# A change to a kernel

A Trainium2 kernel in raw Bass. Each change is traced through the code before it is run; then its result is given, and at the end why.

## The inputs

The reference program's inputs, by name, type and shape:

~~~text
x: float32 [128, 32, 512]
cond_512: float32 [128, 64]
L0_cond_weights: float32 [4, 32, 32, 3]
L0_cond_biases: float32 [4, 32]
L0_cond_mod_w: float32 [4, 32, 64]
L0_cond_mod_b: float32 [4, 32]
L0_ffn_W: float32 [512, 512]
L0_ffn_bias: float32 [512]
L0_ffn_A: float32 [16, 16, 512]
L0_ffn_Bf: float32 [16, 512, 16]
L0_ffn_coeffs: float32 [16]
L0_ffn_scales: float32 [16]
L1_cond_weights: float32 [4, 32, 32, 3]
L1_cond_biases: float32 [4, 32]
L1_cond_mod_w: float32 [4, 32, 64]
L1_cond_mod_b: float32 [4, 32]
L1_ffn_W_base: float32 [512, 512]
L1_ffn_b_base: float32 [512]
L1_ffn_W_router: float32 [8, 512]
L1_ffn_lora_A: float32 [8, 16, 512]
L1_ffn_lora_B: float32 [8, 512, 16]
L2_cond_weights: float32 [4, 32, 32, 3]
L2_cond_biases: float32 [4, 32]
L2_cond_mod_w: float32 [4, 32, 64]
L2_cond_mod_b: float32 [4, 32]
L2_ffn_gate: float32 [8, 16]
L2_ffn_kernel: float32 [512, 512]
L2_ffn_bias: float32 [512]
L2_ffn_lora_A: float32 [16, 32, 512]
L2_ffn_lora_B: float32 [16, 512, 32]
L2_ffn_lora_A_shared: float32 [32, 512]
L2_ffn_lora_B_shared: float32 [512, 32]
L3_cond_weights: float32 [4, 32, 32, 3]
L3_cond_biases: float32 [4, 32]
L3_cond_mod_w: float32 [4, 32, 64]
L3_cond_mod_b: float32 [4, 32]
L3_ffn_W_up: float32 [512, 512]
L3_ffn_gate_w: float32 [4, 512]
L3_ffn_expert_bias: float32 [4]
L3_ffn_lora_A: float32 [4, 8, 512]
L3_ffn_lora_B: float32 [4, 512, 8]
~~~

## The kernel

This version passes the check below. Parts that the changes do not touch are left out, as marked.

~~~python
from contextlib import ExitStack
import numpy as np
import concourse.bass as bass
from concourse import mybir
SAMPLES, CH, LEN = 128, 32, 512
LAYERS, CONVS, TAPS, STYLE = 4, 4, 3, 64
P = 128
ROWS = P // CH
GROUP = ROWS * ROWS
GROUPS = SAMPLES // GROUP
ITERS = GROUPS // 2
KB = LEN // P
HALO = LEN + 2
E1, R1 = 8, 16
R2 = 32
E3, R3 = 4, 8
SCALE = 1.0 / float(np.sqrt(CH * TAPS ** 2))
EPS = 1e-08
Z1 = E1 * R1 + 2 * E1
Z23 = 2 * R2
LORA1_SCALE = 2.0
LOWEST = -3.0e38
F32 = mybir.dt.float32
F32R = mybir.dt.float32r
PASSES = ((0, 0), (0, 1), (1, 0))
ALU = mybir.AluOpType
ACT = mybir.ActivationFunctionType
AX = mybir.AxisListType
T_A, T_A2, T_B, T_B2, T_S = 0, CONVS, CONVS + 1, CONVS + 2, CONVS + 4
T_E = T_S + 1
KINDS = T_E + 4
GF = 2 * ROWS
RAW, TAPS_V, GHOSTS = 2 * TAPS - 1, 2 * TAPS + 2, 2
PAIRS_V = ((3, 0), (1, 1), (5, -1))
PAD = 2
ON_ACT, ON_DVE = (0, 2), (1, 3)
DOWN = (
    ((0, 0),), ((0, 1), (1, 1), (2, 0)), ((1, 0), (2, 1)),
    ((0, 1), (1, 0)), ((0, 0), (1, 1), (2, 1)), ((2, 0),),
)
DOWN_FACTORS = (0.125, 0.375)
def product_tiles(pe, banks, keep, l):
    for s, at, first, count in (*((t, CH * t, 0, TAPS) for t in range(TAPS)),
                                (TAPS, RAW * CH, TAPS - 1, 1), (TAPS + 1, (RAW + 1) * CH, 0, 1)):
        for d in range(ROWS):
            for r in range(ROWS):
                rows, c = slice(CH * r, CH * (r + 1)), (r + d) % ROWS
                last = pe.matmul(banks[r][CH * c:CH * (c + 1), at:at + count * CH], keep["up"][rows, l, s],
                                 keep["w2s"][rows, (r + c) % ROWS, first * CH:(first + count) * CH],
                                 start=(s == 0), stop=True, skip_group_check=True)
    return last
def conv0_tiles(pe, banks, keep, l):
    for t in range(TAPS):
        for d in range(ROWS):
            for r in range(ROWS):
                rows, c = slice(CH * r, CH * (r + 1)), (r + d) % ROWS
                last = pe.matmul(banks[r][CH * c:CH * (c + 1)], keep["cw"][rows, 0, l, t],
                                 keep["xs"][rows, (r + c) % ROWS, t:t + LEN],
                                 start=(t == 0), stop=(t == TAPS - 1), skip_group_check=True)
    return last
def conv2_tiles(pe, banks, keep, u):
    steps = [(tap, 2, 0, PAD + shift, LEN, 0) for tap, shift in PAIRS_V]
    steps += [(TAPS_V, 1, 0, PAD, 1, 0), (TAPS_V + 1, 1, 1, PAD + LEN - 1, 1, LEN - 1)]
    steps += [(0, 1, 1, PAD + 2, LEN, 0), (TAPS_V - 1, 1, 0, PAD - 2, LEN, 0)]
    for i, (tap, count, parity, start, length, at) in enumerate(steps):
        for d in range(2):
            for r in range(ROWS):
# ... lines 68 to 73 left out
    return last
def down_tiles(pe, banks, keep, l, u):
    for t in range(TAPS):
        for d in range(ROWS):
            for h in range(2):
                rows, c = slice(2 * CH * h, 2 * CH * (h + 1)), (2 * h + d) % ROWS
                a = (2 * u + h - c) % ROWS
                last = pe.matmul(banks[2 * u + h][CH * a:CH * (a + 1)], keep["down"][rows, l, t],
                                 keep["y2"][u][rows, c, t:t + LEN],
                                 start=(t == 0), stop=(t == TAPS - 1), skip_group_check=True)
    return last
def setup_program(nc, ctx, io, keep, scratch):
    def sb(name, shape, dt=F32):
        return ctx.enter_context(nc.sbuf_tensor(name, shape, dt))
    def sem(name):
        return ctx.enter_context(nc.semaphore(name))
    LK = LAYERS * CONVS
    GR = GROUPS * ROWS
# ... lines 92 to 99 left out
    SIDES = (0, 1, 3, 2, 2)
# ... lines 101 to 106 left out
    BIASES = LAYERS * 3 * 2 * GR
# ... lines 108 to 112 left out
    DN = LAYERS * TAPS * CH
# ... lines 114 to 137 left out
    bank_a, bank_b = keep["bank_a"], keep["bank_b"]
# ... lines 139 to 148 left out
    mod_done, mod_ready, square_ready, var_done, var_ready, root_ready, chain, a_ready, table_ready = (
        sem(n) for n in ("mod_done", "mod_ready", "square_ready", "var_done", "var_ready",
                         "root_ready", "chain", "a_ready", "table_ready"))
# ... lines 152 to 171 left out
    def column(kind, r):
        return table[:, 0, 0, kind, r:r + 1]
    with nc.Block() as block:
        @block.sync
        def _(sp):
            for name, dst, src in (
                ("cond", cond[:], io["cond"]), ("cond_v", cond_v[:], io["cond_v"]), ("mod_w", mod_w[:], io["mod_w"]), ("mod_b", mod_b[:], io["mod_b"]),
                ("cw", cw[:], io["cw"]), ("conv_b", conv_b[:], io["conv_b"]),
            ):
                sp.dma_start(dst, src).then_inc(loaded[name], 16)
            for b in range(ROWS):
                sp.dma_start(keep["x_in"][:, b], io["x"][0][:, b]).then_inc(keep["x_loaded"][b], 16)
            for name, dst, src in (("coeffs", coeffs[:], io["coeffs"]), ("scales", scales[:], io["scales"]),
                                   ("b0", b0, io["b0"]), ("a0", a0, io["a0"])):
                sp.dma_start(dst, src).then_inc(loaded[name], 16)
            sp.wait_ge(square_ready, 1)
            sp.wait_ge(scale_ready, 1)
            for name, dst, src in (("a1", a1, io["a1"][:, :, 0:P]), ("b1", b1, io["b1"])):
                sp.dma_start(dst, src).then_inc(loaded[name], 16)
            sp.wait_ge(keep["c0_done"], 1)
            for name, dst, src in (("ob", keep["ob"][:], io["ob"]), ("w0", w0[:], io["w"][:, 0]), ("w2", w2[:], io["w"][:, 2]), ("b2", b2[:], io["b2"]), ("a2", a2[:], io["a2"])):
                sp.dma_start(dst, src).then_inc(loaded[name], 16)
            sp.wait_ge(keep["xb_ready"], ROWS)
            for b in range(ROWS):
                sp.dma_start(keep["x_in"][:, b], io["x"][1][:, b]).then_inc(keep["x_loaded"][b], 16)
            sp.wait_ge(w2_ready, KB)
            sp.dma_start(scratch["w2"], w2[:]).then_inc(w2_out, 16)
            for name, eff, i, done, out in (("b2", b2eff, 0, b2_hi, b2_out), ("b2", b2eff, 1, b2_lo, b2_out),
                                            ("a2", a2eff, 0, a2_hi, keep["a2_out"]),
                                            ("a2", a2eff, 1, a2_lo, keep["a2_out"])):
                sp.wait_ge(done, 2)
                for h in range(2):
                    sp.dma_start(scratch[name][i, 4 * h:4 * h + 4].rearrange("b r n -> (b r) n"),
                                 eff[i][:, h].bitcast(F32)).then_inc(out[2 * i + h], 16)
            for s in b2_out:
                sp.wait_ge(s, 16)
            sp.wait_ge(w2_out, 16)
        @block.scalar
        def _(act):
# ... lines 211 to 227 left out
            for dst, src in (
                (keep["ident"][:], io["ident"]), (keep["iota"][:], io["iota"]),
                (keep["eb3"][:], io["eb3"]), (keep["cb3"][:], io["cb3"]),
            ):
                act.dma_start(dst, src).then_inc(kept, 16)
                n += 1
            act.wait_ge(var_ready, 1)
            a.activation(root[:], var[:], ACT.Sqrt).then_inc(root_ready, 1)
            def products(n):
                act.wait_ge(keep["pr_done"], n + 1)
                if n:
                    act.wait_ge(keep["wv_ready"], n)
                for r in range(ROWS):
                    a.activation(raw_v[:, r, 1:RAW + 1].rearrange("p k o -> p (k o)"), bank_a[r][:, 0:RAW * CH],
                                 ACT.Copy).then_inc(keep["raw_ready"], 1)
                    a.activation(wv[:, r, TAPS_V:].rearrange("p k o -> p (k o)"),
                                 bank_a[r][:, RAW * CH:(RAW + GHOSTS) * CH], ACT.Copy).then_inc(keep["ghosts_ready"], 1)
            def evacuate_2(u):
                scale, bank = (T_A + 2, T_A2)[u], (bank_b, bank_a)[u]
                act.wait_ge(keep["c2_done"], u + 1)
                for r in ON_ACT:
                    a.activation(y2[u][:, r, 1:LEN + 1], bank[r][:], ACT.Identity, bias=column(T_B2 + u, r),
                                 scale=column(scale, r)).then_inc(keep["y2_act"], 1)
            products(0)
            act.wait_ge(keep["c0_done"], 1)
            act.wait_ge(a_ready, 1)
            for r in ON_ACT:
                a.activation(y0[:, r, PAD:PAD + LEN], bank_b[r][:], ACT.Identity, bias=column(T_B, r),
                             scale=column(T_A, r)).then_inc(keep["y0_act"], 1)
            act.wait_ge(bias_done, 1)
            for i in range(2):
                a.activation(bias_2[:, 2 * i:2 * i + 2].rearrange("p l k u f -> p (l k u f)"),
                             bank_a[i][:, 0:2 * 3 * 2 * GR], ACT.Copy).then_inc(bias_copied, 1)
            for p in range(KB):
                act.wait_ge(w0_done, p + 1)
                a.activation(w0_add[:, p], w0_ps[p][:], ACT.Copy).then_inc(w0_copied, 1)
            act.wait_ge(table_ready, 1)
            evacuate_2(0)
            evacuate_2(1)
            act.wait_ge(w0_ready, KB)
            for h in range(2):
                act.wait_ge(b2_done, h + 1)
                a.activation(b2eff[0][:, h], b2_ps[h][:], ACT.Copy).then_inc(b2_hi, 1)
            products(1)
            act.wait_ge(blocks, 2 * TAPS)
            for g in range(ROWS):
                rows = slice(CH * g, CH * (g + 1))
                ins = a.activation(keep["down"][rows], w_dn[rows, :, TAPS * (g % 2):TAPS * (g % 2 + 1)], ACT.Copy)
            ins.then_inc(down_ready, 1)
            for name, raw, hi, *_ in small:
                act.wait_ge(loaded[name], 16 * (len(PASSES) if name == "b3" else 1))
                a.activation(hi, raw, ACT.Copy).then_inc(small_hi, 1)
            for h in range(2):
                act.wait_ge(a2_done, h + 1)
                a.activation(a2eff[0][:, h], a2_ps[h][:], ACT.Copy).then_inc(a2_hi, 1)
            act.wait_ge(kept, 16 * n)
        @block.gpsimd
        def _(pool):
            g = nc.gpsimd
            def scaled_weights(n):
                if n:
                    pool.wait_ge(keep["pr_done"], n)
                g.tensor_tensor(w2s[:], cw[:, 2, 0].rearrange("p t o -> p (t o)").unsqueeze(1)
                                .broadcast_to((P, ROWS, TAPS * CH)),
                                table[:, 0, 0, T_A + 1, ROWS * n:ROWS * (n + 1)].unsqueeze(2)
                                .broadcast_to((P, ROWS, TAPS * CH)), ALU.mult).then_inc(keep["w2s_ready"], 1)
            def scaled_input(n):
                for b in range(ROWS):
                    pool.wait_ge(keep["x_loaded"][b], 16 * (n + 1))
                    g.tensor_tensor(xs[:, b, 1:LEN + 1], keep["x_in"][:, b],
                                    column(T_S, ROWS * n + b).broadcast_to((P, LEN)),
                                    ALU.mult).then_inc(keep["xs_ready"], 1)
            def blurred(n):
                pool.wait_ge(keep["raw_ready"], ROWS * (n + 1))
                for i, (src, dst, at) in enumerate(((raw_v, sum_v[0], 1), (sum_v[0], sum_v[1], 1), (sum_v[1], wv, 0))):
                    if i:
                        pool.wait_ge(keep["v_sums"], 2 * n + i)
                    count = RAW + 1 + i
                    ins = g.tensor_tensor(dst[:, :, at:at + count].rearrange("p r k o -> p r (k o)"),
                                          src[:, :, 0:count].rearrange("p r k o -> p r (k o)"),
                                          src[:, :, 1:count + 1].rearrange("p r k o -> p r (k o)"), ALU.add)
                    ins.then_inc(keep["v_sums"] if i < 2 else keep["wv_ready"], 1)
            pool.wait_ge(loaded["cw"], 16)
            pool.wait_ge(scale_ready, 1)
            scaled_weights(0)
            pool.wait_ge(pads_zero, 1)
            scaled_input(0)
            pool.wait_ge(loaded["coeffs"], 16)
            pool.wait_ge(loaded["scales"], 16)
            pool.wait_ge(loaded["b0"], 16)
            g.tensor_tensor(mix[:], coeffs[:], scales[:], ALU.mult).then_inc(mix_done, 1)
            pool.wait_ge(mix_done, 1)
            for kk in range(2):
                g.tensor_tensor(b0[:, kk], b0[:, kk], mix[:, kk:kk + 1].broadcast_to((P, LEN)),
                                ALU.mult).then_inc(b0_ready, 1)
            blurred(0)
            pool.wait_ge(loaded["gate"], 16)
            pool.wait_ge(loaded["delta"], 16)
            for kk in range(4):
                g.tensor_tensor(gmat[:, kk], gate_t[:, kk].unsqueeze(2).broadcast_to((P, 8, R2)),
                                delta[:].unsqueeze(1).broadcast_to((P, 8, R2)), ALU.mult).then_inc(gm_ready, 1)
            pool.wait_ge(loaded["ob"], 16)
            for b in range(ROWS):
                g.tensor_tensor(x[:, b], keep["x_in"][:, b], keep["ob"][:, 0], ALU.add).then_inc(keep["xb_ready"], 1)
            scaled_weights(1)
            pool.wait_ge(loaded["w0"], 16)
            for p in range(KB):
                pool.wait_ge(w0_copied, p + 1)
                g.tensor_tensor(w0[:, p], w0_add[:, p], w0[:, p], ALU.add).then_inc(w0_ready, 1)
            pool.wait_ge(keep["c0_done"], 1)
            scaled_input(1)
            blurred(1)
        @block.vector
        def _(dve):
            v = nc.vector
            steps = 0
            def then(ins):
                nonlocal steps
                steps += 1
                ins.then_inc(chain, 1)
                dve.wait_ge(chain, steps)
            def wide(small_, n):
                return small_.unsqueeze(2).broadcast_to((P, small_.shape[1], n))
# ... lines 351 to 373 left out
            def by_pair(t):
                return t.rearrange("p l (i c) -> p i l c", i=ITERS)
            def m(k, side):
                return by_pair(mod[:, :, k, side])
            def m_v(k, u, ls):
                return by_pair(mod_v[:, ls, k, u])
            def d(side, ls):
                return by_pair(demod[:, ls, side])
            def bias(k, ls):
                return conv_b[:, ls, k].unsqueeze(1).unsqueeze(3).broadcast_to((P, ITERS, ls.stop - ls.start, GF))
# ... lines 384 to 397 left out
            def biases_of(ls):
                for u in range(2):
                    ins = v.tensor_tensor(add[:, :, u, ls], m_v(1, u, ls), bias(2, ls), ALU.mult)
                for u, scale in ((0, T_A + 2), (1, T_A2)):
                    v.tensor_tensor(table[:, :, ls, T_B2 + u], table[:, :, ls, scale], by_pair(bias_2[:, ls, 0, u]), ALU.mult)
                    for end in range(2):
                        ins = v.tensor_tensor(table[:, :, ls, T_E + 2 * u + end], table[:, :, ls, scale],
                                              by_pair(bias_2[:, ls, 1 + end, u]), ALU.mult)
                then(ins)
                for u in range(2):
                    ins = v.tensor_tensor(table[:, :, ls, T_B2 + u], table[:, :, ls, T_B2 + u], add[:, :, u, ls], ALU.add)
                return ins
            S_SIDE = 0
# ... lines 411 to 440 left out
            dve.wait_ge(root_ready, 1)
            scales_of(LAYER_0).then_inc(a_ready, 1)
            dve.wait_ge(a_ready, 1)
            dve.wait_ge(keep["c0_done"], 1)
            for r in ON_DVE:
                v.tensor_scalar(y0[:, r, PAD:PAD + LEN], bank_b[r][:], column(T_A, r), column(T_B, r),
                                ALU.mult, ALU.add).then_inc(keep["y0_dve"], 1)
            def blocks_of(terms):
                out, (t0, f0), *rest = terms
                out = w_dn[:, :, out]
                if not rest:
                    v.tensor_copy(out, part_dn[:, :, t0, f0]).then_inc(blocks, 1)
                    return
                (t1, f1), *rest = rest
                ins = v.tensor_tensor(out, part_dn[:, :, t0, f0], part_dn[:, :, t1, f1], ALU.add)
                for t2, f2 in rest:
                    then(ins)
                    ins = v.tensor_tensor(out, out, part_dn[:, :, t2, f2], ALU.add)
                ins.then_inc(blocks, 1)
            dve.wait_ge(bias_copied, 2)
            biases_of(LAYER_0).then_inc(table_ready, 1)
            dve.wait_ge(table_ready, 1)
            for i, f in enumerate(DOWN_FACTORS):
                ins = v.tensor_scalar(part_dn[:, :, :, i], cw[:, 3], f, None, ALU.mult)
# ... lines 465 to 469 left out
            def evacuate_2(u):
                scale, bank = (T_A + 2, T_A2)[u], (bank_b, bank_a)[u]
                dve.wait_ge(keep["c2_done"], u + 1)
                for r in ON_DVE:
                    v.tensor_scalar(y2[u][:, r, 1:LEN + 1], bank[r][:], column(scale, r), column(T_B2 + u, r),
                                    ALU.mult, ALU.add).then_inc(keep["y2_dve"], 1)
                dve.wait_ge(keep["y2_dve"], 2 * u + 2)
                dve.wait_ge(keep["y2_act"], 2 * u + 2)
                ends = y2[u][:, :, 1:LEN + 1:LEN - 1]
                v.tensor_tensor(ends, ends, table[:, 0, 0, T_E + 2 * u:T_E + 2 * u + 2, 0:ROWS]
                                .rearrange("p e r -> p r e"), ALU.add).then_inc(keep["y2_ends"], 1)
            evacuate_2(0)
            for n in range(TAPS, 2 * TAPS):
# ... lines 483 to 502 left out
        def _(pe):
# ... lines 504 to 520 left out
                for i, k in enumerate(SIDES):
                    out = var_last_ps[:, l] if i == 4 else var_ps[:, l, i]
                    for r in range(ROWS):
                        rows = slice(CH * r, CH * (r + 1))
                        last = pe.matmul(out[rows], sq[rows, l, k, 0], mod_sq[rows, l, i], start=True, stop=True)
            last.then_inc(var_done, 1)
            pe.wait_ge(up_ready, 1)
            pe.wait_ge(keep["w2s_ready"], 1)
            pe.wait_ge(mod_ready, 3)
            product_tiles(pe, bank_a, keep, 0).then_inc(keep["pr_done"], 1)
            pe.wait_ge(keep["xs_ready"], ROWS)
            pe.wait_ge(pads_zero, 1)
            pe.wait_ge(var_ready, 1)
            conv0_tiles(pe, bank_b, keep, 0).then_inc(keep["c0_done"], 1)
            pe.wait_ge(bias_w_ready, 1)
            pe.wait_ge(bias_v_ready, 1)
            pe.wait_ge(keep["raw_ready"], ROWS)
            pe.wait_ge(keep["ghosts_ready"], ROWS)
            for l in range(LAYERS):
                for kind in range(3):
                    at = (l % 2 * 3 + kind) * 2 * GR
                    for r in range(ROWS):
                        rows = slice(CH * r, CH * (r + 1))
                        last = pe.matmul(bank_a[l // 2][rows, at:at + 2 * GR], bias_w[rows, l, r % 2, kind],
                                         bias_v[rows, l].rearrange("p u f -> p (u f)"), start=True, stop=True)
            last.then_inc(bias_done, 1)
# ... lines 547 to 558 left out
            pe.wait_ge(w0_copied, KB)
            conv2_tiles(pe, bank_a, keep, 1).then_inc(keep["c2_done"], 1)
            pe.wait_ge(loaded["as2"], 16)
            pe.wait_ge(loaded["bs2"], 16)
            pe.wait_ge(keep["y2_ends"], 1)
            for p in range(KB):
                pe.matmul(w2_ps[p][:], as2[:, p * P:(p + 1) * P], bs2[:], start=True, stop=True).then_inc(w2_done, 1)
            pe.wait_ge(gm_ready, 4)
            pe.wait_ge(loaded["a2"], 16)
            pe.wait_ge(loaded["b2"], 16)
            g2 = gmat[:].rearrange("p k b r -> p k (b r)")
            for banks, raw, done, added in ((b2_ps, b2, b2_done, 2), (a2_ps, a2, a2_done, KB)):
                pe.wait_ge(w2_ready, added)
                if done is a2_done:
                    pe.wait_ge(keep["w2s_ready"], 2)
                    pe.wait_ge(keep["y2_ends"], 2)
                    product_tiles(pe, bank_a, keep, 0).then_inc(keep["pr_done"], 1)
                for h in range(2):
                    for kk in range(4):
                        last = pe.matmul(banks[h][:], g2[:, kk, h * P:(h + 1) * P], raw[:, kk],
                                         start=(kk == 0), stop=(kk == 3))
                    last.then_inc(done, 1)
            pe.wait_ge(down_ready, 1)
            pe.wait_ge(keep["raw_ready"], 2 * ROWS)
            pe.wait_ge(keep["ghosts_ready"], 2 * ROWS)
            for u in range(2):
                down_tiles(pe, bank_a, keep, 0, u).then_inc(keep["dn_done"], 1)
def main_program(nc, ctx, io, keep, scratch):
    def sb(name, shape, dt=F32):
        return ctx.enter_context(nc.sbuf_tensor(name, shape, dt))
    def sem(name):
        return ctx.enter_context(nc.semaphore(name))
# ... lines 591 to 593 left out
    y2, y3 = keep["y2"], keep["y3"]
    y3t = [sb(f"y3t_{part}", [P, KB, GROUP * CH], F32R) for part in ("hi", "lo")]
    z_raw = sb("z_raw", [P, GROUP * CH])
    logits = sb("logits", [P, GROUP * CH])
# ... lines 598 to 606 left out
    bank_a, bank_b = keep["bank_a"], keep["bank_b"]
# ... lines 608 to 618 left out
    c0_done, pr_done, w2s_ready, v_sums, wv_ready, raw_ready, ghosts_ready, y0_act, y0_dve = (
        keep[n] for n in ("c0_done", "pr_done", "w2s_ready", "v_sums", "wv_ready", "raw_ready", "ghosts_ready",
                          "y0_act", "y0_dve"))
    y2_act, y2_dve, y2_ends = (keep[n] for n in ("y2_act", "y2_dve", "y2_ends"))
# ... lines 623 to 628 left out
    STEP = 2 * LAYERS
    PHASES = ITERS * STEP
    EFF = (1, 4)
    def layer(n):
        return n % STEP // 2
    def group(n):
        return 2 * (n // STEP) + n % 2
    def tiles(n, t):
        return ROWS * n + t
    def evacuated(n, t=2):
        return 2 * n + t
    USES = 5
    def use(n):
        return USES * (n // STEP) + (0, 1, 2 + n % 2, 4)[layer(n)]
    MADE = [u for u in range(USES * ITERS) if u < USES or u % USES in (2, 3)]
    MADE_IN = {(0, 1, STEP - 5, STEP - 3, STEP - 2)[u % USES] + STEP * (u // USES): u for u in MADE}
    def made(u, t):
        return KB * MADE.index(u) + t
    def loads(u):
        return sum(1 for v in range(USES, u + 1) if v % 2 == u % 2 and v not in MADE)
    def before(n, layers):
        return sum(1 for i in range(n) if layer(i) in layers)
    def biased(n, t):
        return ROWS * before(n, (0, 1, 2)) + t
    def column(n, kind, r):
        at = ROWS * (n % 2) + r
        return keep["tab"][:, n // STEP, layer(n), kind, at:at + 1]
    def columns(n, kind):
        at = ROWS * (n % 2)
        return keep["tab"][:, n // STEP, layer(n), kind, at:at + ROWS]
    with nc.Block() as block:
        @block.sync
        def _(sp):
            def load_x(G):
                for b in range(ROWS):
                    sp.dma_start(x_in[:, b], io["x"][G][:, b]).then_inc(x_loaded[b], 16)
            def load_adapters(it):
                for g in range(2):
                    for j, (i_a, i_b) in enumerate(PASSES):
                        rows = slice(R2 * j, R2 * (j + 1))
                        sp.dma_start(keep["a2s"][rows, g].bitcast(F32),
                                     scratch["a2"][i_a][2 * it + g]).then_inc(adapters_loaded, 16)
                        sp.dma_start(keep["b2s"][rows, g].bitcast(F32),
                                     scratch["b2"][i_b][2 * it + g]).then_inc(adapters_loaded, 16)
            def load_raw(l):
                src = scratch["w2"] if l == 2 else io["w"][:, l]
                sp.dma_start(w_raw[:], src).then_inc(w_raw_loaded, 16)
            def keep_weights(u, l):
                sp.wait_ge(w_lo, made(u, KB))
                for i in range(2):
                    sp.dma_start(scratch["w"][i, l], w[u % 2][i][:].bitcast(F32)).then_inc(w_kept, 16)
            def load_weights(u, l):
                for i in range(2):
                    sp.dma_start(w[u % 2][i][:].bitcast(F32), scratch["w"][i, l]).then_inc(w_loaded[u % 2], 16)
# ... lines 683 to 687 left out
            for n in range(1, PHASES + 1):
# ... lines 689 to 718 left out
                m = n - 1
                if m >= 0 and layer(m) == LAYERS - 1:
                    for b in range(ROWS):
                        sp.wait_ge(x_ready, tiles(m, b + 1))
                        sp.dma_start(io["out"][group(m)][:, b], out_tiles[b % 2][:]).then_inc(stored[b % 2], 16)
            for u in range(2):
                sp.wait_ge(stored[u], 16 * GROUPS * 2)
        @block.gpsimd
        def _(pool):
            g_ = nc.gpsimd
            def scaled_weights(n):
                pool.wait_ge(pr_done, n)
                g_.tensor_tensor(w2s[:], keep["cw"][:, 2, layer(n)].rearrange("p t o -> p (t o)").unsqueeze(1)
                                 .broadcast_to((P, ROWS, TAPS * CH)),
                                 columns(n, T_A + 1).unsqueeze(2).broadcast_to((P, ROWS, TAPS * CH)),
                                 ALU.mult).then_inc(w2s_ready, 1)
            def blurred(n):
                pool.wait_ge(raw_ready, tiles(n, ROWS))
                chain_ = ((raw_v, sum_v[0], 1), (sum_v[0], sum_v[1], 1), (sum_v[1], wv, 0))
                for i, (src, dst, at) in enumerate(chain_):
                    if i:
                        pool.wait_ge(v_sums, 2 * n + i)
                    count = RAW + 1 + i
                    ins = g_.tensor_tensor(dst[:, :, at:at + count].rearrange("p r k o -> p r (k o)"),
                                           src[:, :, 0:count].rearrange("p r k o -> p r (k o)"),
                                           src[:, :, 1:count + 1].rearrange("p r k o -> p r (k o)"), ALU.add)
                    ins.then_inc(v_sums if i < 2 else wv_ready, 1)
            for n in range(1, PHASES):
                l, g = layer(n), n % 2
                src = x[g] if l else x_in
                for b in range(ROWS if n > 1 else 0):
                    if l:
                        pool.wait_ge(x_ready, tiles(n - 2, b + 1))
                    else:
                        pool.wait_ge(x_loaded[b], 16 * (group(n) + 1))
                    pool.wait_ge(c0_done, n)
                    nc.gpsimd.tensor_tensor(xs[:, b, 1:LEN + 1], src[:, b], column(n, T_S, b).broadcast_to((P, LEN)),
                                            ALU.mult).then_inc(xs_ready, 1)
                if n - 1 in MADE_IN:
                    u = MADE_IN[n - 1]
                    raw = w_sum if u % USES in (2, 3) else w_raw
                    for k in range(KB):
                        pool.wait_ge(w_hi, made(u, k + 1))
                        nc.gpsimd.tensor_tensor(w[u % 2][1][:, k], raw[:, k], w[u % 2][0][:, k].bitcast(F32),
                                                ALU.subtract).then_inc(w_lo, 1)
                if l < LAYERS - 1:
                    for b in range(ROWS):
                        if l == 0 and n >= 2:
                            pool.wait_ge(x_ready, tiles(n - 2, b + 1))
                        nc.gpsimd.tensor_tensor(x[g][:, b], src[:, b], keep["ob"][:, l], ALU.add).then_inc(xb_ready, 1)
                if n + 1 < PHASES:
                    scaled_weights(n + 1)
                    blurred(n + 1)
        @block.scalar
        def _(act):
            a = nc.scalar
            def evacuate_0(n):
                act.wait_ge(c0_done, n + 1)
                for r in ON_ACT:
                    a.activation(y0[:, r, PAD:PAD + LEN], bank_b[r][:], ACT.Identity, bias=column(n, T_B, r), scale=column(n, T_A, r)).then_inc(y0_act, 1)
            def evacuate_2(n, u):
                scale, bank = (T_A + 2, T_A2)[u], (bank_b, bank_a)[u]
                act.wait_ge(c2_done, 2 * n + u + 1)
                for r in ON_ACT:
                    a.activation(y2[u][:, r, 1:LEN + 1], bank[r][:], ACT.Identity, bias=column(n, T_B2 + u, r), scale=column(n, scale, r)).then_inc(y2_act, 1)
            def evacuate_3(n):
                for u in range(2):
                    act.wait_ge(dn_done, 2 * n + u + 1)
                    r = ON_ACT[u]
                    a.activation(y3[:, r], bank_a[r][:], ACT.Identity, bias=keep["cb3"][:, layer(n):layer(n) + 1], scale=column(n, T_A + 3, r)).then_inc(y3_act, 1)
            def products(n):
                act.wait_ge(pr_done, n + 1)
                act.wait_ge(wv_ready, n)
                for r in range(ROWS):
                    a.activation(raw_v[:, r, 1:RAW + 1].rearrange("p k o -> p (k o)"), bank_a[r][:, 0:RAW * CH],
                                 ACT.Copy).then_inc(raw_ready, 1)
                    a.activation(wv[:, r, TAPS_V:].rearrange("p k o -> p (k o)"),
                                 bank_a[r][:, RAW * CH:(RAW + GHOSTS) * CH], ACT.Copy).then_inc(ghosts_ready, 1)
            def turned(m):
                for k in range(KB):
                    act.wait_ge(tr_done, tiles(m, k + 1))
                    a.activation(y3t[0][:, k], bank_a[k][:], ACT.Copy).then_inc(y3t_hi, 1)
            def adapter(m):
                l = layer(m)
                if l in (1, 3):
                    act.wait_ge(z_done, before(m, (1, 3)) + 1)
                if l == 1:
                    a.activation(z_raw[:], z_ps[:], ACT.Copy)
                    a.activation(logits[0:2 * E1], logit_ps[0:2 * E1], ACT.Copy).then_inc(z_raw_ready, 1)
                elif l == 3:
                    a.activation(z_raw[:], z_ps[:], ACT.Copy).then_inc(z_raw_ready, 1)
            def exponentials(m):
                if layer(m) == 1:
                    act.wait_ge(exp_in, before(m, (1,)) + 1)
                    a.activation(ex[:], r_a[:], ACT.Exp).then_inc(exp_done, 1)
            def adapter_turned(m):
                if layer(m) in (1, 3):
                    rows = E1 * R1 if layer(m) == 1 else len(PASSES) * E3 * R3
                    act.wait_ge(zt_done, before(m, (1, 3)) + 1)
                    a.activation(zt[0][0:rows], zt_ps[0:rows], ACT.Copy).then_inc(zt_hi, 1)
            def weights_hi(u):
                raw = w_raw
                if u % USES in (2, 3):
                    raw = w_sum
                    act.wait_ge(w_sum_ready, KB * (2 * (u // USES) + u % USES - 1))
                    act.wait_ge(lin_done, tiles(STEP * (u // USES) + 2 * (u % USES - 1), 0))
                    if u < USES:
                        act.wait_ge(w_kept, 32 * (u - 1))
                else:
                    if u:
                        act.wait_ge(w_raw_loaded, 16 * (u - (u == 4)))
                    if u == 4:
                        act.wait_ge(lin_done, tiles(STEP - 3, 0))
                for k in range(KB):
                    a.activation(w[u % 2][0][:, k], raw[:, k], ACT.Copy).then_inc(w_hi, 1)
            evacuate_3(0)
            weights_hi(0)
            for n in range(1, PHASES + 1):
                m, convolve = n - 1, n < PHASES
                if convolve:
                    evacuate_0(n)
                turned(m)
                if convolve:
                    evacuate_2(n, 0)
                    evacuate_2(n, 1)
                adapter(m)
                exponentials(m)
                if n + 1 < PHASES:
                    products(n + 1)
                adapter_turned(m)
                if n in MADE_IN:
                    weights_hi(MADE_IN[n])
                if convolve:
                    evacuate_3(n)
        @block.vector
        def _(dve):
            v = nc.vector
            steps = 0
            def then(ins):
                nonlocal steps
                steps += 1
                ins.then_inc(rchain, 1)
                dve.wait_ge(rchain, steps)
            def evacuate_0(n):
                dve.wait_ge(c0_done, n + 1)
                for r in ON_DVE:
                    v.tensor_scalar(y0[:, r, PAD:PAD + LEN], bank_b[r][:], column(n, T_A, r), column(n, T_B, r),
                                    ALU.mult, ALU.add).then_inc(y0_dve, 1)
            def evacuate_2(n, u):
                scale, bank = (T_A + 2, T_A2)[u], (bank_b, bank_a)[u]
                dve.wait_ge(c2_done, 2 * n + u + 1)
                for r in ON_DVE:
                    v.tensor_scalar(y2[u][:, r, 1:LEN + 1], bank[r][:], column(n, scale, r), column(n, T_B2 + u, r),
                                    ALU.mult, ALU.add).then_inc(y2_dve, 1)
                dve.wait_ge(y2_dve, tiles(n, 2 * u + 2))
                dve.wait_ge(y2_act, tiles(n, 2 * u + 2))
                ends = y2[u][:, :, 1:LEN + 1:LEN - 1]
                at = ROWS * (n % 2)
                v.tensor_tensor(ends, ends, keep["tab"][:, n // STEP, layer(n), T_E + 2 * u:T_E + 2 * u + 2, at:at + ROWS]
                                .rearrange("p e r -> p r e"), ALU.add).then_inc(y2_ends, 1)
            def evacuate_3(n):
                for u in range(2):
                    dve.wait_ge(dn_done, 2 * n + u + 1)
                    r = ON_DVE[u]
                    v.tensor_scalar(y3[:, r], bank_a[r][:], column(n, T_A + 3, r), keep["cb3"][:, layer(n):layer(n) + 1],
                                    ALU.mult, ALU.add).then_inc(y3_dve, 1)
            def turned(m):
                for k in range(KB):
                    dve.wait_ge(y3t_hi, tiles(m, k + 1))
                    v.tensor_tensor(y3t[1][:, k], bank_a[k][:], y3t[0][:, k].bitcast(F32),
                                    ALU.subtract).then_inc(y3t_ready, 1)
            def residual(m, b):
                l, g = layer(m), m % 2
                dve.wait_ge(lin_done, tiles(m, b + 1))
                if l < LAYERS - 1:
                    dve.wait_ge(xb_ready, biased(m, b + 1))
                    result = x[g][:, b]
                else:
                    result = out_tiles[b % 2][:]
                    if group(m) or b >= 2:
                        dve.wait_ge(stored[b % 2], 16 * (2 * group(m) + b // 2))
                v.tensor_tensor(result, lin_ps[b][:], x[g][:, b], ALU.add).then_inc(x_ready, 1)
            def wide(small, e):
                return small[:].unsqueeze(2).broadcast_to((P, ROWS, e))
            def best(scores, e, mask, top):
                iota = keep["iota"][:, 0:e].unsqueeze(1).broadcast_to((P, ROWS, e))
                then(v.tensor_reduce(top[:], scores, AX.X, ALU.max))
                then(v.tensor_tensor(r_b[:, :, 0:e], scores, wide(top, e), ALU.is_equal))
                then(v.tensor_tensor(r_b[:, :, 0:e], r_b[:, :, 0:e], iota, ALU.mult))
                then(v.tensor_reduce(ix[:], r_b[:, :, 0:e], AX.X, ALU.min))
                then(v.tensor_tensor(mask[:, :, 0:e], wide(ix, e), iota, ALU.is_equal))
# ... lines 910 to 947 left out
            def effective(m, half):
                if m % STEP not in EFF:
                    return
                e = 2 * (m // STEP) + EFF.index(m % STEP)
                dve.wait_ge(w_raw_loaded, 16 * (2 if m < STEP else 4))
                if e:
                    u = USES * ((e - 1) // 2) + 2 + (e - 1) % 2
                    dve.wait_ge(w_lo, made(u, KB))
                for k in (2 * half, 2 * half + 1):
                    dve.wait_ge(eff_done, KB * e + k + 1)
                    v.tensor_tensor(w_sum[:, k], bank_b[k][:], w_raw[:, k], ALU.add).then_inc(w_sum_ready, 1)
            def adapter_turned(m):
                l = layer(m)
                if l in (1, 3):
                    rows = slice(0, E1 * R1) if l == 1 else slice(2 * E3 * R3, 3 * E3 * R3)
                    dve.wait_ge(zt_hi, before(m, (1, 3)) + 1)
                    v.tensor_tensor(zt[1 if l == 1 else 0][rows], zt_ps[rows], zt[0][rows].bitcast(F32),
                                    ALU.subtract).then_inc(zt_ready, 1)
# ... lines 966 to 990 left out
        @block.tensor
        def _(pe):
            def conv0(n):
                if n >= 2:
                    pe.wait_ge(x_ready, tiles(n - 2, ROWS))
                    if (n - 2) % STEP in EFF:
                        pe.wait_ge(w_sum_ready, summed(n - 2) + KB)
                pe.wait_ge(xs_ready, tiles(n, ROWS))
                conv0_tiles(pe, bank_b, keep, layer(n)).then_inc(c0_done, 1)
            def products(n):
                pe.wait_ge(w2s_ready, n + 1)
                pe.wait_ge(y2_ends, 2 * n)
                product_tiles(pe, bank_a, keep, layer(n)).then_inc(pr_done, 1)
            def conv2(n, u):
                if u == 0:
                    pe.wait_ge(y0_act, evacuated(n))
                    pe.wait_ge(y0_dve, evacuated(n))
                    pe.wait_ge(wv_ready, n + 1)
                    pe.wait_ge(ghosts_ready, tiles(n, ROWS))
                elif n:
                    pe.wait_ge(y3t_ready, tiles(n - 1, KB))
                conv2_tiles(pe, (bank_b, bank_a)[u], keep, u).then_inc(c2_done, 1)
            def down(n, u):
                pe.wait_ge(y2_ends, 2 * n + 2)
                if n + 1 < PHASES:
                    pe.wait_ge(raw_ready, tiles(n + 1, ROWS))
                    pe.wait_ge(ghosts_ready, tiles(n + 1, ROWS))
                down_tiles(pe, bank_a, keep, layer(n), u).then_inc(dn_done, 1)
            def turn(m):
                pe.wait_ge(y3_act, evacuated(m))
                pe.wait_ge(y3_dve, evacuated(m))
                for k in range(KB):
                    for b in range(ROWS):
                        ins = pe.transpose(bank_a[k][:, P * b:P * (b + 1)], y3[:, b, P * k:P * (k + 1)], ident[:])
                    ins.then_inc(tr_done, 1)
            def adapter(m, convolve):
# ... lines 1027 to 1030 left out
                if convolve:
                    pe.wait_ge(y2_ends, 2 * (m + 1) + 1)
                else:
                    pe.wait_ge(x_ready, tiles(m - 1, ROWS))
# ... lines 1035 to 1045 left out
            def effective(m, half):
                if m % STEP not in EFF:
                    return
                g = EFF.index(m % STEP)
                pe.wait_ge(adapters_loaded, 192 * (m // STEP + 1))
                if half:
                    pe.wait_ge(x_ready, tiles(m, 2))
                for k in (2 * half, 2 * half + 1):
                    pe.matmul(bank_b[k][:], keep["a2s"][:, g, P * k:P * (k + 1)], keep["b2s"][:, g],
                              start=True, stop=True).then_inc(eff_done, 1)
            def to_tokens(m):
                l = layer(m)
                if l not in (1, 3):
                    return
                pe.wait_ge(z_raw_ready, before(m, (1, 3)) + 1)
                for t in range(ROWS):
                    tokens = slice(P * t, P * (t + 1))
                    ins = pe.transpose(z_ps[:, tokens], z_raw[:, tokens], ident[:])
                    if l == 1:
                        ins = pe.transpose(logit_ps[:, tokens], logits[:, tokens], ident[:])
                ins.then_inc(z_turned, 1)
            def adapter_turn(m):
                l = layer(m)
                if l not in (1, 3):
                    return
                rows = E1 * R1 if l == 1 else len(PASSES) * E3 * R3
                pe.wait_ge(z_ready, before(m, (1, 3)) + 1)
                for t in range(ROWS):
                    ins = pe.transpose(zt_ps[0:rows, P * t:P * (t + 1)], z[:, t, 0:rows], ident[:])
                ins.then_inc(zt_done, 1)
            def base(m, b):
                l = layer(m)
                for k in range(KB):
                    for i, (yi, wi) in enumerate(PASSES):
                        ins = pe.matmul(lin_ps[b][:], y3t[yi][:, k, P * b:P * (b + 1)], w[use(m) % 2][wi][:, k],
                                        start=(k == 0 and i == 0), stop=(k == KB - 1 and i == 2 and l in (0, 2)))
                if l in (0, 2):
                    ins.then_inc(lin_done, 1)
            def adapted(m, b):
                l = layer(m)
                if l not in (1, 3):
                    return
                tokens = slice(P * b, P * (b + 1))
                if l == 1:
                    for i, (zi, bi) in enumerate(PASSES):
                        ins = pe.matmul(lin_ps[b][:], zt[zi][:, tokens], keep["b1"][bi][:], start=False, stop=(i == 2))
                else:
                    ins = pe.matmul(lin_ps[b][:], zt[0][0:len(PASSES) * E3 * R3, tokens], keep["b3s"][:],
                                    start=False, stop=True)
                ins.then_inc(lin_done, 1)
            def weights(m, convolve):
                if convolve:
                    pe.wait_ge(y2_ends, 2 * (m + 1) + 1)
                u = use(m)
                if u in MADE:
                    pe.wait_ge(w_lo, made(u, KB))
                else:
                    pe.wait_ge(w_loaded[u % 2], 32 * loads(u))
            def linear_back(m):
                adapter_turn(m)
                base(m, 2)
                pe.wait_ge(zt_ready, before(m, (1, 3)) + 1)
                for b in range(3):
                    adapted(m, b)
                base(m, 3)
                adapted(m, 3)
            def summed(m):
                return KB * (2 * (m // STEP) + EFF.index(m % STEP))
            for n in range(1, PHASES + 1):
                m, convolve = n - 1, n < PHASES
                adapts = layer(m) in (1, 3)
                if convolve:
                    conv0(n)
# ... lines 1119 to 1121 left out
                    conv2(n, 1)
                if adapts:
                    adapter(m, convolve)
                pe.wait_ge(y3t_ready, tiles(m, KB))
                weights(m, convolve)
                base(m, 0)
                effective(m, 0)
                if adapts:
                    to_tokens(m)
                    base(m, 1)
                if n + 1 < PHASES:
                    products(n + 1)
                if adapts:
                    linear_back(m)
                else:
                    base(m, 1)
                    if m % STEP in EFF:
                        pe.wait_ge(w_sum_ready, summed(m) + 2)
                    base(m, 2)
                    base(m, 3)
                    effective(m, 1)
                if convolve:
                    down(n, 0)
                    down(n, 1)
def build(nc, io):
    with ExitStack() as ctx:
        def sb(name, shape, dt=F32):
            return ctx.enter_context(nc.sbuf_tensor(name, shape, dt))
        def pair(name, shape):
            return [sb(f"{name}_{part}", shape, F32R) for part in ("hi", "lo")]
        def ksem(name):
            return ctx.enter_context(nc.semaphore(name))
        keep = {
            **{n: ksem(n) for n in ("xs_ready", "c0_done", "pr_done", "w2s_ready", "v_sums", "wv_ready", "raw_ready",
                                    "ghosts_ready", "y0_act", "y0_dve", "c2_done", "dn_done", "xb_ready",
                                    "y2_act", "y2_dve", "y2_ends")},
            "a2_out": [ksem(f"a2_out{i}") for i in range(4)],
            "bank_a": [ctx.enter_context(nc.psum_tensor(f"bank_a{r}", [P, LEN], F32)) for r in range(ROWS)],
            "bank_b": [ctx.enter_context(nc.psum_tensor(f"bank_b{r}", [P, LEN], F32)) for r in range(ROWS)],
# ... lines 1161 to 1172 left out
            "x_loaded": [ctx.enter_context(nc.semaphore(f"x_loaded{b}")) for b in range(ROWS)],
# ... lines 1174 to 1190 left out
        scratch = {
            "w": nc.dram_tensor("w_scratch", [2, LAYERS, P, KB, LEN], F32).ap(),
            "w2": nc.dram_tensor("w2_scratch", [P, KB, LEN], F32).ap(),
            "a2": nc.dram_tensor("a2_scratch", [2, 8, R2, LEN], F32).ap(),
            "b2": nc.dram_tensor("b2_scratch", [2, 8, R2, LEN], F32).ap(),
# ... lines 1196 to 1200 left out
def host_layout(i):
    c = np.ascontiguousarray
    def rows(a):
        return c(a.reshape((KB, P) + a.shape[1:]).swapaxes(0, 1))
    def rep(a):
        return c(np.tile(a, (ROWS,) + (1,) * (a.ndim - 1)))
    def every(a):
        return c(np.tile(a[None], (P,) + (1,) * a.ndim))
# ... lines 1209 to 1215 left out
    at = np.arange(ROWS)
# ... lines 1217 to 1228 left out
    return {k: c(a) for k, a in {
# ... lines 1230 to 1242 left out
        "iota": np.tile(np.arange(8, dtype=np.float32) - 8.0, (P, 1)),
# ... lines 1244 to 1248 left out
        "delta": np.tile(np.eye(R2, dtype=np.float32), (ROWS, 1)),
# ... lines 1250 to 1256 left out
def kernel(**inputs):
    import concourse.bacc as bacc
    from concourse.bass_utils import run_bass_kernel_spmd
    arrays = host_layout({k: np.asarray(v) for k, v in inputs.items()})
    nc = bacc.Bacc("TRN2", target_bir_lowering=False, num_devices=1)
    io = {k: nc.dram_tensor(f"in_{k}", a.shape, mybir.dt.from_np(a.dtype), kind="ExternalInput").ap()
          for k, a in arrays.items()}
    io["out"] = nc.dram_tensor("out_x", arrays["x"].shape, F32, kind="ExternalOutput").ap()
    build(nc, io)
    r = run_bass_kernel_spmd(nc, [{f"in_{k}": a for k, a in arrays.items()}], core_ids=[0])
    y = r.results[0]["out_x"].reshape(GROUPS, ROWS, CH, ROWS, LEN)
    return np.ascontiguousarray(y.transpose(0, 1, 3, 2, 4)).reshape(SAMPLES, CH, LEN)
~~~

## The check

Each version is built for the chip and then run in the instruction-level simulator with its race detector on. The run must end, and the outputs must be finite and agree with the reference within bounds. A version can fail by a data race, a semaphore race, a deadlock, NaN or inf, wrong values, a read of memory that it has not written, or a refusal by the build. The simulator fills memory that was never written with NaN and refuses most reads of bytes that still belong to an earlier tile. The race detector takes semaphore waits and drains, with what follows from them, as order. Queue order serves between TensorE's matmuls and transposes, except in the row-tile case below; on another engine it does not order a compute instruction's write after an earlier compute instruction's read, whatever the distance. It also counts as data races, when nothing orders them, two engines on one PSUM bank and 32-partition quadrant, reads included; two matmuls from different row tiles of one tiling mode into one bank and quadrant; and two Pool instructions in which different Q7 cores both read or both write the same 16 partitions, the cores being counted from each operand's start partition. A wait on an engine's compute instruction covers its earlier compute instructions. Most reads of SBUF or PSUM bytes last written under another tensor's name are refused, padding included.

## Change 1, to the kernel above

~~~diff
--- before.py
+++ after.py
@@ -39,9 +39,10 @@
     ((0, 1), (1, 0)), ((0, 0), (1, 1), (2, 1)), ((2, 0),),
 )
 DOWN_FACTORS = (0.125, 0.375)
-def product_tiles(pe, banks, keep, l):
-    for s, at, first, count in (*((t, CH * t, 0, TAPS) for t in range(TAPS)),
-                                (TAPS, RAW * CH, TAPS - 1, 1), (TAPS + 1, (RAW + 1) * CH, 0, 1)):
+def product_tiles(pe, banks, keep, l, ghosts):
+    parts = (tuple((t, CH * t, 0, TAPS) for t in range(TAPS)),
+             ((TAPS, RAW * CH, TAPS - 1, 1), (TAPS + 1, (RAW + 1) * CH, 0, 1)))
+    for s, at, first, count in parts[ghosts]:
         for d in range(ROWS):
             for r in range(ROWS):
                 rows, c = slice(CH * r, CH * (r + 1)), (r + d) % ROWS
@@ -234,7 +235,7 @@
             act.wait_ge(var_ready, 1)
             a.activation(root[:], var[:], ACT.Sqrt).then_inc(root_ready, 1)
             def products(n):
-                act.wait_ge(keep["pr_done"], n + 1)
+                act.wait_ge(keep["pr_done"], 2 * n + 2)
                 if n:
                     act.wait_ge(keep["wv_ready"], n)
                 for r in range(ROWS):
@@ -286,7 +287,7 @@
             g = nc.gpsimd
             def scaled_weights(n):
                 if n:
-                    pool.wait_ge(keep["pr_done"], n)
+                    pool.wait_ge(keep["pr_done"], 2 * n)
                 g.tensor_tensor(w2s[:], cw[:, 2, 0].rearrange("p t o -> p (t o)").unsqueeze(1)
                                 .broadcast_to((P, ROWS, TAPS * CH)),
                                 table[:, 0, 0, T_A + 1, ROWS * n:ROWS * (n + 1)].unsqueeze(2)
@@ -320,7 +321,9 @@
             for kk in range(2):
                 g.tensor_tensor(b0[:, kk], b0[:, kk], mix[:, kk:kk + 1].broadcast_to((P, LEN)),
                                 ALU.mult).then_inc(b0_ready, 1)
+            pool.wait_ge(a_ready, 1)
             blurred(0)
+            pool.wait_ge(table_ready, 1)
             pool.wait_ge(loaded["gate"], 16)
             pool.wait_ge(loaded["delta"], 16)
             for kk in range(4):
@@ -527,7 +530,8 @@
             pe.wait_ge(up_ready, 1)
             pe.wait_ge(keep["w2s_ready"], 1)
             pe.wait_ge(mod_ready, 3)
-            product_tiles(pe, bank_a, keep, 0).then_inc(keep["pr_done"], 1)
+            for part in range(2):
+                product_tiles(pe, bank_a, keep, 0, part).then_inc(keep["pr_done"], 1)
             pe.wait_ge(keep["xs_ready"], ROWS)
             pe.wait_ge(pads_zero, 1)
             pe.wait_ge(var_ready, 1)
@@ -572,7 +576,8 @@
                 if done is a2_done:
                     pe.wait_ge(keep["w2s_ready"], 2)
                     pe.wait_ge(keep["y2_ends"], 2)
-                    product_tiles(pe, bank_a, keep, 0).then_inc(keep["pr_done"], 1)
+                    for part in range(2):
+                        product_tiles(pe, bank_a, keep, 0, part).then_inc(keep["pr_done"], 1)
                 for h in range(2):
                     for kk in range(4):
                         last = pe.matmul(banks[h][:], g2[:, kk, h * P:(h + 1) * P], raw[:, kk],
@@ -727,7 +732,7 @@
         def _(pool):
             g_ = nc.gpsimd
             def scaled_weights(n):
-                pool.wait_ge(pr_done, n)
+                pool.wait_ge(pr_done, 2 * n)
                 g_.tensor_tensor(w2s[:], keep["cw"][:, 2, layer(n)].rearrange("p t o -> p (t o)").unsqueeze(1)
                                  .broadcast_to((P, ROWS, TAPS * CH)),
                                  columns(n, T_A + 1).unsqueeze(2).broadcast_to((P, ROWS, TAPS * CH)),
@@ -787,7 +792,7 @@
                     r = ON_ACT[u]
                     a.activation(y3[:, r], bank_a[r][:], ACT.Identity, bias=keep["cb3"][:, layer(n):layer(n) + 1], scale=column(n, T_A + 3, r)).then_inc(y3_act, 1)
             def products(n):
-                act.wait_ge(pr_done, n + 1)
+                act.wait_ge(pr_done, 2 * n + 2)
                 act.wait_ge(wv_ready, n)
                 for r in range(ROWS):
                     a.activation(raw_v[:, r, 1:RAW + 1].rearrange("p k o -> p (k o)"), bank_a[r][:, 0:RAW * CH],
@@ -997,10 +1002,13 @@
                         pe.wait_ge(w_sum_ready, summed(n - 2) + KB)
                 pe.wait_ge(xs_ready, tiles(n, ROWS))
                 conv0_tiles(pe, bank_b, keep, layer(n)).then_inc(c0_done, 1)
-            def products(n):
-                pe.wait_ge(w2s_ready, n + 1)
-                pe.wait_ge(y2_ends, 2 * n)
-                product_tiles(pe, bank_a, keep, layer(n)).then_inc(pr_done, 1)
+            def products(n, part):
+                if n >= PHASES:
+                    return
+                if part == 0:
+                    pe.wait_ge(w2s_ready, n + 1)
+                    pe.wait_ge(y2_ends, 2 * n)
+                product_tiles(pe, bank_a, keep, layer(n), part).then_inc(pr_done, 1)
             def conv2(n, u):
                 if u == 0:
                     pe.wait_ge(y0_act, evacuated(n))
@@ -1128,13 +1136,12 @@
                 effective(m, 0)
                 if adapts:
                     to_tokens(m)
-                    base(m, 1)
-                if n + 1 < PHASES:
-                    products(n + 1)
+                products(n + 1, 0)
+                base(m, 1)
+                products(n + 1, 1)
                 if adapts:
                     linear_back(m)
                 else:
-                    base(m, 1)
                     if m % STEP in EFF:
                         pe.wait_ge(w_sum_ready, summed(m) + 2)
                     base(m, 2)
~~~

### Trace

**Step 1. The hunks in order.**
- `product_tiles` gains `ghosts`. Part 0 is s = 0, 1, 2 (columns 0..159 of `bank_a[r]`), part 1 is s = 3, 4 (columns 160..223). `start=(s == 0)` is unchanged.
- Setup ACT `products`: the `pr_done` wait goes from n+1 to 2n+2.
- Setup Pool `scaled_weights`: the `pr_done` wait goes from n to 2n.
- Setup Pool: new waits, `a_ready >= 1` before `blurred(0)` and `table_ready >= 1` after it.
- Setup PE, twice: two `product_tiles` calls, each incrementing `pr_done`.
- Main Pool `scaled_weights`: wait 2n. Main ACT `products`: wait 2n+2.
- Main PE `products(n, part)`: the guard `n >= PHASES` moves inside, and the waits apply to part 0 only.
- Main PE loop: the order becomes `products(n+1,0)`, `base(m,1)`, `products(n+1,1)` for every layer.

**Step 2. Counts of `pr_done`.** GROUPS = 8, ITERS = 4, STEP = 8, PHASES = 32. Setup makes products 0 and 1, leaving the value at 4. Main trip n makes products n+1, and after products k the value is 2k+2.
- ACT `products(2)` waits 6, `products(16)` waits 34, `products(31)` waits 64. Each is the increment of part 1.
- Pool `scaled_weights(n)` overwrites `w2s` and needs products n−1 finished: 2(n−1)+2 = 2n. For n = 2 it waits 4, for n = 31 it waits 62. Part 1 reads `w2s` too and is covered.
- The guard: trips 31 and 32 call `products(32, ·)` and `products(33, ·)`, which return, as the old `n + 1 < PHASES` did.
- All increments come from matmuls. The Trainium skill, "TensorE: Matmul & The Clock Gate", states that matmuls start and finish in program order, so each value has one producer. No printed wait on `pr_done` keeps the old scale.

**Step 3. Written-bits across the split.** Does part 1, with no `start`, still overwrite? In part 0 the s = 0 matmul into `banks[r]`, quadrant c, has `start=True`. The Trainium skill, "PSUM — Partial Sum Buffer", states that this clears the bits of the whole bank on the quadrants written, and that a later matmul without the flag overwrites where the bit is clear. Over d = 0..3 every quadrant of every `bank_a[r]` is cleared. Part 0 sets columns up to 64+96 = 160 only. Part 1 writes 160..191 and 192..223, where bits stay clear unless an intervening matmul writes `bank_a`. In setup nothing intervenes. In main, `base(m, 1)` does, writing `lin_ps[1]`.

**Step 4. Which bank is `lin_ps[1]`?** Its definition is not printed. `build` allocates four `bank_a` and four `bank_b` tensors of 2 KiB per partition, which is all 8 banks, so `lin_ps[1]` is one of them. In the passing order for layers 1 and 3, `base(m, 1)` ran before `products(n+1)`, which writes all four `bank_a` banks with `start=True`, and `adapted(m, 1)` then accumulated into `lin_ps[1]` with `start=False`. That is correct only outside `bank_a`. The wait in `weights`, `y2_ends >= 2*(m+1)+1`, is the evacuation of `bank_b` (u = 0), which agrees. So `base(m, 1)` leaves the bits of `bank_a` alone, and neither part disturbs its sum.

**Step 5. Part 0 moved ahead of `base(m, 1)`.** For layers 0 and 2, part 0 stands where `products` stood, and `base(m, 1)` moves ahead of the ghost matmuls. Its inputs are covered by `y3t_ready` and `weights`, waited earlier in the trip. No wait stood between its old and new place except those of `products`, which part 0 still issues first. For layers 1 and 3, `base(m, 1)` moves behind the waits of part 0. `w2s_ready >= n+2` comes from Pool `scaled_weights(n+1)`, `y2_ends >= 2n+2` from DVE `evacuate_2(n, 1)`. `base(m, 1)` increments nothing when l is 1 or 3, so nobody waits on it sooner than `adapted`.

**Step 6. A cycle through the later `pr_done`?** `pr_done` = 2n+4 now follows `base(m, 1)`, which has no wait of its own, and part 1 has none either. Once part 0 issues, the increment arrives. For layers 0 and 2, `lin_done` for b = 1 comes earlier than before and in the same b order. `effective(m, 0)` writes `bank_b[0]`, `bank_b[1]` before both orders alike. The wait `w_sum_ready >= summed(m) + 2` still precedes `base(m, 2)`. The relative order of all `bank_b` writers is unchanged.

**Step 7. Row tiles.** Matmuls into `banks[r]` always use row tile r in both parts, so one bank sees one row tile. `base` writes a different bank in the full-array mode. The next writer of `bank_a` is `down`, behind `raw_ready` and `ghosts_ready`, which follow ACT's wait for 2n+4. For adapter layers `z_ps`, `logit_ps` and `zt_ps` are not printed; `to_tokens` still precedes all product matmuls and `linear_back` still follows them, so their order against `bank_a` writes holds.

**Step 8. Pool wait on `a_ready`.** DVE increments it from `scales_of(LAYER_0)` after `root_ready`. The DVE lines before it are partly left out. DVE reaches that point without `blurred(0)`, unless it waited on a later Pool increment (`wv_ready`, `gm_ready`, `xb_ready`, `w0_ready`). The chain is `var_done`, `var_ready`, Sqrt, `root_ready`, all ahead of ACT's `products(0)`. A wait can only add order here.

**Step 9. Pool wait on `table_ready`.** Does its first increment need Pool work now held back (`gm_ready`, `xb_ready`, `scaled_weights(1)`, `w0_ready`, `scaled_input(1)`)? DVE runs `biases_of(LAYER_0)` after `bias_copied >= 2` and `c0_done >= 1`. ACT gives `bias_copied` after `products(0)`, `c0_done`, `a_ready`, `bias_done`. PE gives `bias_done` after `bias_w_ready`, `bias_v_ready`, `raw_ready >= 4`, `ghosts_ready >= 4`; `c0_done` needs `xs_ready >= 4` from `scaled_input(0)`, which precedes the new waits. The producers of `bias_w_ready` and `bias_v_ready` are in no printed Pool line. SP's loads before `sp.wait_ge(keep["xb_ready"], ROWS)` are issued regardless; the one after, `x[1]`, feeds only `scaled_input(1)`. ACT's unprinted lines precede `products(0)`. On the printed lines no cycle forms.

**Step 10. Could different increments meet the new waits?** One increment of each semaphore is printed, both from DVE, and ACT already waits for the same value 1 on both. Any further increment would sit in unprinted lines.

**Step 11. Forecast.** The doubled counts agree at every printed wait, the ghost matmuls still find clear bits, and the new Pool waits have producers independent of the held work. The riskiest new access is part 1 writing columns 160..223 of `bank_a` without `start` after `base(m, 1)`; it is closed by `start=(s == 0)` in part 0 with `lin_ps[1]` outside `bank_a`, and its reader is closed by `act.wait_ge(pr_done, 2 * n + 2)`. A deadlock through unprinted setup waits is the remaining possibility. The version should pass.

Verdict before the run: it passes the check (chance of passing: 88 in 100).

### Result

The version passed the check.

## Why change 1 passed

A near version failed with a data race:

~~~text
PsumBankConflict: PSUM bank conflict (core 0): Activation READ(bank_a0) and the earlier PE WRITE(bank_a0) both use PSUM bank 0, partitions 0-31, and nothing orders them: the earlier instruction is PE instruction #869 and engine Activation is only synchronized with PE instructions through #856.
Prior Instruction I-5388 :  PE Matmult out=[dt.float32@bank_a0_set+160:[[512, 32], [1, 32]]] in=[dt.float32@w2s_set+64:[[384, 32], [1, 32]], dt.float32@w_up_set+256:[[640, 32], [1, 32]]] start_tensor_calc=False stop_tensor_calc=True tile_size=(32, 32) tile_position=(0, 0) 
[cut]
~~~

From that version to this one:

~~~diff
--- before.py
+++ after.py
@@ -793,12 +793,9 @@
                     a.activation(y3[:, r], bank_a[r][:], ACT.Identity, bias=keep["cb3"][:, layer(n):layer(n) + 1], scale=column(n, T_A + 3, r)).then_inc(y3_act, 1)
             def products(n):
-                act.wait_ge(pr_done, 2 * n + 1)
+                act.wait_ge(pr_done, 2 * n + 2)
                 act.wait_ge(wv_ready, n)
                 for r in range(ROWS):
                     a.activation(raw_v[:, r, 1:RAW + 1].rearrange("p k o -> p (k o)"), bank_a[r][:, 0:RAW * CH],
                                  ACT.Copy).then_inc(raw_ready, 1)
-            def ghosts(n):
-                act.wait_ge(pr_done, 2 * n + 2)
-                for r in range(ROWS):
                     a.activation(wv[:, r, TAPS_V:].rearrange("p k o -> p (k o)"),
                                  bank_a[r][:, RAW * CH:(RAW + GHOSTS) * CH], ACT.Copy).then_inc(ghosts_ready, 1)
@@ -854,5 +851,4 @@
                 if n + 1 < PHASES:
                     products(n + 1)
-                    ghosts(n + 1)
                 adapter_turned(m)
                 if n in MADE_IN:
~~~

The split of `product_tiles` makes TensorE write `bank_a[r]` twice, with `base(m, 1)` in between. The exposed place is ACT's first read of that bank in main `products(n)`. `act.wait_ge(pr_done, 2 * n + 2)` holds it until part 1 is done.

The near version waited `2 * n + 1`, met by part 0 alone, and read `bank_a[r][:, 0:RAW * CH]`, columns 0..159. The prior instruction in the message, I-5388, writes `bank_a0_set+160`, 32 columns, without start: the s = 3 ghost matmul, `at = RAW * CH` = 160. The message is cut before the ACT instruction, but the raw copy is the only ACT read of `bank_a[0]` between the waits for `2 * n + 1` and `2 * n + 2`, and the 12 PE instructions between #856 and #869 match the 12 matmuls of `base(m, 1)`. The columns are disjoint, but both use bank 0, partitions 0-31, and ACT was ordered through PE #856 while the write is #869.

The rule is in the message and in the Trainium skill, "PSUM — Partial Sum Buffer": two engines on one bank and quadrant collide even at different columns, with an error status and mostly wrong data read. In the kernel before the change one increment followed all five steps, so `n + 1` covered the ghosts. Pool's `2 * n` likewise keeps `w2s` until part 1 has read it. A chip run of either version: not run.

The trace in hindsight. Step 2 decided it: ACT's waits of 6, 34 and 64 are each the increment of part 1. Step 11 named that wait as closing the read, though no step stated why disjoint columns need it, the bank and quadrant rule.

Step 9 is false in one detail: the load of `x[1]` feeds only `scaled_input(1)` within setup, but main Pool trip n = 1 also reads `x_in`, to add `keep["ob"]` into `x[g]`. That read follows all of Pool's setup work, so no cycle results. 

Step 4 inferred the bank of `lin_ps[1]`, which is not printed. Steps 7 to 10 rested on left-out lines: `z_ps`, `logit_ps`, `zt_ps`, the setup DVE lines and the producers of `bias_w_ready` and `bias_v_ready`. The pass settles these for the simulator: no deadlock from the waits on `a_ready` and `table_ready`, no semaphore race, and outputs within bounds.

To carry over. When a matmul sequence into one PSUM bank is split into parts with separate increments, check that another engine's read of that bank and quadrant waits for the last part, or that every part it does not wait for waits for the read, even where its columns are written by the first part only.
